# A change to a kernel

A Trainium2 kernel in Tile for eight cores. Each change is traced through the code before it is run; then its result is given, and at the end why.

## The inputs

From the reference program:

~~~python
kernel_name = 'mk_seq_preln_d1_jaxref_r8_923712'
_drawn_inputs = setup_float32
def setup_float32(seed: int=0):
    np.random.seed(seed)
    _w = jnp.asarray
    def _L0_attn_setup():
        import jax, jax.numpy as jnp
        import numpy as np
        D_MODEL = 128
        D_STATE = 16
        D_CONV = 4
        EXPAND = 2
        D_INNER = EXPAND * D_MODEL
        DT_RANK = (D_MODEL + 15) // 16
        BATCH = 2
        SEQLEN = 256
        key = jax.random.key(0)
        ks = jax.random.split(key, 8)
        s = lambda k, shape, scale: jax.random.normal(k, shape, dtype=jnp.float32) * scale
        return {'x': s(ks[0], (BATCH, SEQLEN, D_MODEL), 1.0), 'W_in': s(ks[1], (D_MODEL, 2 * D_INNER), D_MODEL ** (-0.5)), 'conv_w': s(ks[2], (D_INNER, 1, D_CONV), 0.3), 'conv_b': jnp.zeros((D_INNER,), dtype=jnp.float32), 'W_x': s(ks[3], (D_INNER, DT_RANK + 2 * D_STATE), D_INNER ** (-0.5)), 'W_dt': s(ks[4], (DT_RANK, D_INNER), 2.0 * DT_RANK ** (-0.5)), 'b_dt': s(ks[5], (D_INNER,), 0.1), 'A_log': jnp.log(jnp.tile(jnp.arange(1, D_STATE + 1, dtype=jnp.float32), (D_INNER, 1))), 'D': jnp.ones((D_INNER,), dtype=jnp.float32), 'W_out': s(ks[6], (D_INNER, D_MODEL), D_INNER ** (-0.5))}
    _L0_attn_in = _L0_attn_setup()
    def _L0_ffn_setup():
        import jax, jax.numpy as jnp
        import numpy as np
        B, T, C = (4, 256, 128)
        E, FF, TOPK = (8, 256, 2)
        key = jax.random.key(0)
        k1, k2, k3, k4 = jax.random.split(key, 4)
        s_in = 1.0 / np.sqrt(C)
        s_ff = 1.0 / np.sqrt(FF)
        return {'x': jax.random.normal(k1, (B, T, C), dtype=jnp.float32), 'gate_w': jax.random.normal(k2, (E, C), dtype=jnp.float32) * s_in, 'w1': jax.random.normal(k3, (E, FF, C), dtype=jnp.float32) * s_in, 'w2': jax.random.normal(k4, (E, C, FF), dtype=jnp.float32) * s_ff}
    _L0_ffn_in = _L0_ffn_setup()
    _d = {'L0_attn_x': _L0_attn_in['x'], 'L0_attn_W_in': _L0_attn_in['W_in'], 'L0_attn_conv_w': _L0_attn_in['conv_w'], 'L0_attn_conv_b': _L0_attn_in['conv_b'], 'L0_attn_W_x': _L0_attn_in['W_x'], 'L0_attn_W_dt': _L0_attn_in['W_dt'], 'L0_attn_b_dt': _L0_attn_in['b_dt'], 'L0_attn_A_log': _L0_attn_in['A_log'], 'L0_attn_D': _L0_attn_in['D'], 'L0_attn_W_out': _L0_attn_in['W_out'], 'L0_ffn_gate_w': _L0_ffn_in['gate_w'], 'L0_ffn_w1': _L0_ffn_in['w1'], 'L0_ffn_w2': _L0_ffn_in['w2']}
    _x0 = _d['L0_attn_x']
    _d['L0_attn_x'] = jax.random.normal(jax.random.fold_in(jax.random.key(0), 1), (32, 256, 128), dtype=_x0.dtype)
    del _x0
    return _d
def setup_float32(seed=0):
    import zlib
    import numpy as np
    out = dict(_drawn_inputs(seed))
    spreads = {'L0_attn_conv_b': (0.0, 0.1), 'L0_attn_D': (1.0, 0.2)}
    factors = {'L0_attn_b_dt': 3.332}
    for name, (base, spread) in spreads.items():
        noise = np.random.default_rng([zlib.crc32(name.encode()), seed]).standard_normal(out[name].shape)
        drawn = base * np.exp(spread * noise) if base else spread * noise
        out[name] = jnp.asarray(drawn.astype(out[name].dtype))
    for name, factor in factors.items():
        out[name] = (out[name] * factor).astype(out[name].dtype)
    return out
def setup_inputs():
    return {k: jnp.asarray(v).astype(jnp.bfloat16) for k, v in setup_float32(0).items()}
~~~

## The kernel

This version passes the check below.

~~~python
import concourse.bass as bass
import concourse.tile as tile
from concourse import mybir
from contextlib import ExitStack
F32 = mybir.dt.float32
BF = mybir.dt.bfloat16
AF = mybir.ActivationFunctionType
ALU = mybir.AluOpType
ET = mybir.EngineType
PSUM = bass.MemoryType.PSUM
NE = 8
NS = 16
UNITS = [(0, 1), (1, 1), (2, 1), (3, 1)]
def tok(ap, j):
    base = (j // 2) * 256
    return ap[:, base + j % 2:base + 256:2]
def input_shard_spec():
    return {"L0_attn_x": (("core_a", "core_b", "hbm"), None, None)}
def kernel(tc, ins, outs):
    nc = tc.nc
    out = outs[0]
    x_d = ins["L0_attn_x"]
    groups = [list(range(8))]
    nu = len(UNITS)
    with ExitStack() as es:
        cp = es.enter_context(tc.sbuf_pool(name="const", bufs=1))
        hp = es.enter_context(tc.sbuf_pool(name="head", bufs=2))
        wp = es.enter_context(tc.sbuf_pool(name="work", bufs=2))
        dp = es.enter_context(tc.tile_pool(name="dscr", bufs=1, space=bass.MemoryType.DRAM))
        pb = es.enter_context(tc.tile_pool(name="pb", bufs=3, space=PSUM))
        py = es.enter_context(tc.tile_pool(name="py", bufs=2, space=PSUM))
        pm = es.enter_context(tc.tile_pool(name="pm", bufs=3, space=PSUM))
        x_sb = {}
        for u, (s0, ns) in enumerate(UNITS):
            x_sb[u] = cp.tile([128, 2 * ns, 128], BF, name=f"x{u}")
        def load_x(u, eng):
            s0, ns = UNITS[u]
            eng.dma_start(out=x_sb[u][:].rearrange("p (s j) c -> p s (j c)", j=2),
                          in_=x_d[s0:s0 + ns, :, :].rearrange("s (p j) c -> p s (j c)", j=2))
        load_x(0, nc.sync)
        cw1 = cp.tile([1, 1024], BF, name="cw1")
        nc.scalar.dma_start(out=cw1[:], in_=ins["L0_attn_conv_w"][:, :, :].rearrange("d o k -> o (d k)"))
        w_in = cp.tile([128, 512], BF, name="w_in")
        nc.sync.dma_start(out=w_in[:], in_=ins["L0_attn_W_in"][:, :])
        a_log = cp.tile([128, 2, NS], BF, name="a_log")
        nc.scalar.dma_start(out=a_log[:], in_=ins["L0_attn_A_log"][:, :].rearrange("(j p) n -> p j n", p=128))
        smb = cp.tile([6, 128], BF, name="smb")
        for i, k in enumerate(["L0_attn_conv_b", "L0_attn_b_dt", "L0_attn_D"]):
            nc.sync.dma_start(out=smb[2 * i:2 * i + 2, :], in_=ins[k][:].rearrange("(j p) -> j p", p=128))
        load_x(1, nc.sync)
        w_x = cp.tile([128, 2, 40], BF, name="w_x")
        nc.sync.dma_start(out=w_x[:], in_=ins["L0_attn_W_x"][:, :].rearrange("(j p) n -> p j n", p=128))
        w_dt = cp.tile([8, 256], BF, name="w_dt")
        nc.sync.dma_start(out=w_dt[:], in_=ins["L0_attn_W_dt"][:, :])
        load_x(2, nc.sync)
        load_x(3, nc.sync)
        w_out = cp.tile([128, 2, 128], BF, name="w_out")
        gw = cp.tile([8, 128], BF, name="gw")
        w1 = cp.tile([128, NE, 2, 128], BF, name="w1")
        w2 = cp.tile([128, NE, 256], BF, name="w2")
        ones = cp.tile([128, 128], BF, name="ones")
        nc.vector.memset(ones[:], 1.0)
        ident = cp.tile([128, 128], BF, name="ident")
        nc.gpsimd.affine_select(out=ident[:], in_=ones[:], pattern=[[1, 128]], compare_op=ALU.is_equal,
                                fill=0.0, base=0, channel_multiplier=-1)
        mhalf = cp.tile([128, 4], F32, name="mhalf")
        nc.vector.memset(mhalf[:], -0.5)
        eps = cp.tile([128, 1], F32, name="eps")
        nc.vector.memset(eps[:], 1e-5)
        sm = cp.tile([128, 3, 2], F32, name="sm")
        negA = cp.tile([128, 2, NS], F32, name="negA")
        expA = cp.tile([128, 2, NS], F32, name="expA")
        wk = [cp.tile([128, 4, 128], BF, name=f"wk{i}") for i in range(2)]
        dD = cp.tile([128, 2, 128], BF, name="dD")
        wxT = cp.tile([8, 256], BF, name="wxT")
        wxd = cp.tile([128, 2, 256], BF, name="wxd")
        gT = cp.tile([128, 8], BF, name="gT")
        w1T = cp.tile([128, NE, 256], BF, name="w1T")
        w2T = cp.tile([128, NE, 2, 128], BF, name="w2T")
        def warm(n, w=128):
            ps = pm.tile([128, 128], F32, name="ps_w", tag="mm")
            for i in range(n):
                nc.tensor.matmul(ps[:, 0:w], lhsT=ones[:], rhs=ones[:, 0:w], start=True, stop=True)
        S = {}
        for u, (s0, ns) in enumerate(UNITS):
            S[u] = dict(ntt=2 * ns, T=256 * ns, ns=ns, s0=s0, G=2 // ns)
        clk = {"A": 0.0, "V": 0.0, "P": 0.0, "T": 0.0}
        def E(e, dur, dep=0.0):
            clk[e] = max(clk[e], dep) + dur
            return clk[e] + 0.1
        def vec(n, fast=False):
            return 0.068 + n * (0.00052 if fast else 0.00104)
        def act(n, ptr=False):
            return (0.145 if ptr else 0.055) + n * 0.00083
        def pe(n):
            return n * 0.0005
        def act_free(cost):
            if eptr[0] >= NSTEP or gcur[0] < 0:
                return clk["A"] + cost < clk["V"] + (0.6 if gcur[0] < NSTEP else 0.0)
            return eptr[0] - gcur[0] >= 7 and clk["A"] < clk["V"] + 1.0
        def copy(out_, in_, n, dep, force=None):
            if (act_free(act(n) - vec(n)) if force is None else force == "A"):
                nc.scalar.copy(out_, in_)
                return E("A", act(n), dep)
            nc.vector.tensor_copy(out_, in_)
            return E("V", vec(n), dep)
        def ln_stats(u, src, tag, on_act, dep):
            ntt = S[u]["ntt"]
            st = wp.tile([128, ntt, 6], F32, name="st", tag="st" + tag)
            mv = wp.tile([128, ntt, 2], F32, name="mv", tag="mv" + tag)
            for j in range(ntt):
                nc.vector.bn_stats(out=st[:, j, :], in_=src[:, j, :])
            for j in range(ntt):
                nc.vector.bn_aggr(out=mv[:, j, :], in_=st[:, j, :])
            t = E("V", 0.28 * ntt + 0.1, dep)
            rs = wp.tile([128, ntt], F32, name="rstd", tag="rstd" + tag)
            if on_act:
                nc.scalar.activation(out=rs[:], in_=mv[:, :, 1], func=AF.Ln, bias=eps[:])
                nc.scalar.activation(out=rs[:], in_=rs[:], func=AF.Exp, scale=-0.5)
            else:
                nc.vector.tensor_scalar(out=rs[:], in0=mv[:, :, 1], scalar1=1e-5, scalar2=None, op0=ALU.add)
                nc.gpsimd.tensor_tensor(out=rs[:], in0=rs[:], in1=mhalf[:, 0:ntt], op=ALU.pow)
                t = E("P", 1.0, E("V", 0.07))
            return mv, rs, t
        def ln_apply(u, src, dst, mv, rs, dep):
            ntt = S[u]["ntt"]
            for j in range(ntt):
                nc.vector.tensor_scalar(out=dst[:, j, :], in0=src[:, j, :], scalar1=mv[:, j, 0:1],
                                        scalar2=rs[:, j:j + 1], op0=ALU.subtract, op1=ALU.mult)
            return E("V", 0.22 * ntt, dep)
        def head_a(u):
            d = S[u]
            ntt, ns = d["ntt"], d["ns"]
            mv, rs, t = ln_stats(u, x_sb[u], "a", u == 0, 0.0)
            yield t
            xln = hp.tile([128, ntt, 128], BF, name="xln", tag="xln", bufs=2)
            t = ln_apply(u, x_sb[u], xln, mv, rs, t)
            yield t
            xT = hp.tile([128, ns, 260], BF, name=f"xT{u}", bufs=1)
            nc.gpsimd.memset(xT[:, :, 0:4], 0.0)
            ps = pm.tile([128, ns, 256], BF, name="ps_t", tag="mm")
            for j in range(ntt):
                nc.tensor.transpose(ps[:, j // 2, (j % 2) * 128:(j % 2) * 128 + 128], xln[:, j, :], ident[:])
            t = E("T", pe(128 * ntt), t)
            yield t
            nc.vector.tensor_copy(xT[:, :, 4:260].rearrange("p s (q j) -> p s j q", j=2), ps[:].rearrange("p s (j q) -> p s j q", j=2))
            d["xT"] = xT
            yield E("V", vec(256 * ns), t)
        def head_u(u):
            d = S[u]
            ntt, T, ns, xT = d["ntt"], d["T"], d["ns"], d["xT"]
            uu = d["u"] = hp.tile([128, 2, T], BF, name=f"uu{u}", bufs=1)
            for dt in range(2):
                ps = pm.tile([128, T], F32, name="ps_c", tag="mm")
                for k in range(4):
                    nc.tensor.matmul(ps[:].rearrange("p (s t) -> p s t", s=ns), lhsT=wk[dt][:, k, :],
                                     rhs=xT[:, :, 1 + k:257 + k], start=(k == 0), stop=(k == 3))
                t = E("T", pe(4 * T))
                nc.scalar.activation(out=uu[:, dt, :], in_=ps[:], func=AF.Silu, bias=sm[:, 0, dt:dt + 1])
                t = E("A", act(T, True), t)
                yield t
        def head_r(u):
            d = S[u]
            T, ns = d["T"], d["ns"]
            d["rs"] = hp.tile([128, 2, T], BF, name=f"rs{u}", bufs=1)
            for dt in range(2):
                ps = pm.tile([128, T], F32, name="ps_r", tag="mm")
                nc.tensor.matmul(ps[:].rearrange("p (s t) -> p s t", s=ns), lhsT=w_in[:, 256 + dt * 128:384 + dt * 128],
                                 rhs=d["xT"][:, :, 4:260], start=True, stop=True)
                nc.scalar.activation(out=d["rs"][:, dt, :], in_=ps[:], func=AF.Silu)
                t = E("A", act(T), E("T", pe(T)))
                yield 0.0
        def head_x(u):
            d = S[u]
            ntt, T, uu = d["ntt"], d["T"], d["u"]
            psb = pm.tile([128, ntt, NS], F32, name="ps_B", tag="mm")
            for j in range(ntt):
                for dt in range(2):
                    nc.tensor.matmul(psb[:, j, :], lhsT=tok(uu[:, dt, :], j), rhs=w_x[:, dt, 8:24],
                                     start=(dt == 0), stop=(dt == 1))
            t = E("T", 0.08 * ntt)
            ps = pm.tile([NS, T], F32, name="ps_x", tag="mm")
            for dt in range(2):
                nc.tensor.matmul(ps[:], lhsT=w_x[:, dt, 24:40], rhs=uu[:, dt, :], start=(dt == 0), stop=(dt == 1))
            t2 = E("T", pe(2 * T))
            yield t
            bt = d["bt"] = hp.tile([128, ntt, NS], BF, name=f"bt{u}", bufs=1)
            nc.vector.tensor_copy(bt[:], psb[:])
            E("V", 0.12, t)
            d["diag"] = hp.tile([128, ntt, NS, 128], BF, name=f"diag{u}", bufs=1)
            if u > 0:
                pool_q.append((u, diag_all(u, 4)))
            dbc = hp.tile([NS, T], BF, name=f"dbc{u}", bufs=1)
            t = copy(dbc[:], ps[:], T, t2, "V" if u == 0 else None)
            scr = dp.tile([NS, T], BF, name=f"scr{u}")
            nc.sync.dma_start(out=scr[:], in_=dbc[:])
            crep = d["crep"] = hp.tile([128, NS, T], BF, name=f"crep{u}", bufs=1)
            for q in range(4):
                nc.sync.dma_start(out=crep[:, 4 * q:4 * q + 4, :], in_=scr[4 * q:4 * q + 4, :].partition_broadcast(128))
            yield t
        def head_d(u):
            d = S[u]
            T, uu = d["T"], d["u"]
            dl = d["dl_"] = hp.tile([128, 2, T], BF, name=f"dl{u}", bufs=1)
            for dt in range(2):
                ps = pm.tile([128, T], F32, name="ps_d", tag="mm")
                for j in range(2):
                    nc.tensor.matmul(ps[:], lhsT=wxd[:, j, dt * 128:(dt + 1) * 128], rhs=uu[:, j, :], start=(j == 0), stop=(j == 1))
                nc.scalar.activation(out=dl[:, dt, :], in_=ps[:], func=AF.Softplus, bias=sm[:, 1, dt:dt + 1])
                t = E("A", act(T, True), E("T", pe(2 * T)))
                yield t
        def head_e(u):
            d = S[u]
            ntt, T, ns, dl = d["ntt"], d["T"], d["ns"], d["dl_"]
            du = hp.tile([128, 2, T], BF, name="du", tag="du", bufs=1)
            duT = d["duT"] = hp.tile([128, ntt, 256], BF, name=f"duT{u}", bufs=1)
            pst = pm.tile([128, ntt, 256], BF, name="ps_t2", tag="mm")
            for dt in range(2):
                if dt == 1 and u == 0:
                    warm(6)
                nc.vector.tensor_tensor(out=du[:, dt, :], in0=dl[:, dt, :], in1=d["u"][:, dt, :], op=ALU.mult)
                for j in range(ntt):
                    nc.tensor.transpose(pst[:, j, dt * 128:(dt + 1) * 128], tok(du[:, dt, :], j), ident[:])
            for s in range(ns):
                nc.vector.memset(dl[:, :, s * 256:s * 256 + 1], 1e30)
            d["dl"] = dl
            t = E("V", 2 * vec(T, True) + 0.05)
            d["t_dl"] = t
            t = E("T", pe(T * 2), t)
            yield t
            t = copy(duT[:], pst[:], 2 * T, t, "V" if u == 0 else None)
            d["t_duT"] = t
            d["yg"] = hp.tile([128, 2, T], BF, name=f"yg{u}", bufs=1)
            d["ready"] = True
            yield t
        def diag(u, n0, n1):
            d = S[u]
            for j in range(d["ntt"]):
                nc.gpsimd.affine_select(out=d["diag"][:, j, n0:n1, :], in_=d["bt"][:, j, n0:n1, None].to_broadcast([128, n1 - n0, 128]),
                                        pattern=[[0, n1 - n0], [1, 128]], compare_op=ALU.is_equal, fill=0.0, base=0,
                                        channel_multiplier=-1)
                d["t_diag"] = E("P", 0.1 + 0.122 * (n1 - n0))
                if j == d["ntt"] - 1:
                    d["ndiag"] = n1
                yield 0.0
        def diag_all(u, step):
            for n0 in range(0, NS, step):
                yield from diag(u, n0, n0 + step)
        STEPS = []
        for u in range(nu):
            for dt in range(2):
                for n in range(0, NS, S[u]["G"]):
                    STEPS.append((u, dt, n))
        NSTEP = len(STEPS)
        at_, bt_, ht_, yt = {}, {}, {}, {}
        hct = []
        ygq = []
        eptr = [0]
        def emit_exp():
            k = eptr[0]
            u, dt, n = STEPS[k]
            d = S[u]
            T, G = d["T"], d["G"]
            a = wp.tile([128, G, T], F32, name="a", tag="a", bufs=16)
            for i in range(G):
                nc.scalar.activation(out=a[:, i, :], in_=d["dl"][:, dt, :], func=AF.Exp, scale=negA[:, dt, n + i:n + i + 1])
            at_[k] = (a, E("A", G * (0.188 + 0.00083 * T), d["t_dl"]))
            eptr[0] += 1
        def emit_b(g):
            u, dt, n = STEPS[g]
            d = S[u]
            T, G = d["T"], d["G"]
            b = pb.tile([128, 512], F32, name="b", tag="b")
            for i in range(G):
                for j in range(d["ntt"]):
                    nc.tensor.matmul(tok(b[:, i * T:(i + 1) * T], j), lhsT=d["duT"][:, j, dt * 128:(dt + 1) * 128],
                                     rhs=d["diag"][:, j, n + i, :], start=True, stop=True)
            bt_[g] = (b, E("T", 0.25, max(d["t_duT"], d["t_diag"] if d["ndiag"] <= n + G else 0.0)))
        def emit_scan(g):
            h = wp.tile([128, 512], BF, name="h", tag="h", bufs=8)
            a, ta = at_.pop(g)
            b, tb = bt_.pop(g)
            nc.vector.tensor_tensor_scan(out=h[:], data0=a[:].rearrange("p g t -> p (g t)"), data1=b[:],
                                         initial=0.0, op0=ALU.mult, op1=ALU.add)
            ht_[g] = (h, E("V", 1.12, max(ta, tb)))
        def emit_hc(g):
            u, dt, n = STEPS[g]
            d = S[u]
            hc = wp.tile([128, 512], BF, name="hc", tag="hc", bufs=10)
            h, th = ht_.pop(g)
            if g < NSTEP - 3 and clk["P"] < clk["V"] + PLAG:
                eng = nc.gpsimd
                t = E("P", 1.11, th)
            else:
                eng = nc.vector
                t = E("V", 0.335, th)
            eng.tensor_tensor(out=hc[:], in0=h[:], in1=d["crep"][:, n:n + d["G"], :].rearrange("p g t -> p (g t)"), op=ALU.mult)
            hct.append((g, hc, t))
        def emit_y():
            g, hc, th = hct.pop(0)
            u, dt, n = STEPS[g]
            d = S[u]
            T, G = d["T"], d["G"]
            if n == 0:
                yt[(u, dt)] = py.tile([128, T], F32, name="y", tag="y")
            y = yt[(u, dt)]
            for i in range(G):
                nc.tensor.matmul(y[:], lhsT=ident[:], rhs=hc[:, i * T:(i + 1) * T], start=(n + i == 0), stop=False)
            t = E("T", pe(512), th)
            if n + G == NS:
                nc.tensor.matmul(y[:], lhsT=dD[:, dt, :], rhs=d["u"][:, dt, :], start=False, stop=True)
                t = E("T", pe(T))
                ygq.append((u, dt, t))
        def emit_yg():
            u, dt, t = ygq.pop(0)
            d = S[u]
            nc.vector.tensor_tensor(out=d["yg"][:, dt, :], in0=yt.pop((u, dt))[:], in1=d["rs"][:, dt, :], op=ALU.mult)
            t = E("V", vec(d["T"]), t)
            if dt == 1:
                tasks.append([t, mk_moe(u)])
        def tail_a(u):
            d = S[u]
            ntt, T = d["ntt"], d["T"]
            po = pm.tile([128, ntt, 128], F32, name="ps_o", tag="mm")
            for j in range(ntt):
                for dt in range(2):
                    nc.tensor.matmul(po[:, j, :], lhsT=tok(d["yg"][:, dt, :], j), rhs=w_out[:, dt, :],
                                     start=(dt == 0), stop=(dt == 1))
            t = E("T", pe(256 * ntt))
            yield t
            x1 = d["x1"] = hp.tile([128, ntt, 128], F32, name="x1")
            nc.vector.tensor_tensor(out=x1[:], in0=po[:], in1=x_sb[u][:], op=ALU.add)
            t = E("V", vec(128 * ntt), t)
            mv, rs, t = ln_stats(u, x1, "b", False, t)
            yield t
            xn = hp.tile([128, ntt, 128], BF, name="xn", tag="xln", bufs=2)
            t = ln_apply(u, x1, xn, mv, rs, t)
            yield t
            ps = pm.tile([128, T], BF, name="ps_t3", tag="mm")
            for j in range(ntt):
                nc.tensor.transpose(ps[:, j * 128:(j + 1) * 128], xn[:, j, :], ident[:])
            t = E("T", pe(T), t)
            yield t
            xnT = d["xnT"] = hp.tile([128, T], BF, name="xnT")
            t = copy(xnT[:], ps[:], T, t)
            yield t
            pr = pm.tile([128, ntt, NE], F32, name="ps_g", tag="mm")
            for j in range(ntt):
                nc.tensor.matmul(pr[:, j, :], lhsT=xnT[:, j * 128:(j + 1) * 128], rhs=gT[:], start=True, stop=True)
            d["pr"] = pr
            d["t_pr"] = E("T", 0.06 * ntt, t)
        def router(u):
            d = S[u]
            ntt = d["ntt"]
            sc = wp.tile([128, ntt, NE], F32, name="sc", tag="sc")
            nc.vector.tensor_copy(sc[:], d["pr"][:])
            mx = wp.tile([128, ntt, 8], F32, name="mx", tag="mx")
            rp = wp.tile([128, ntt, 8], F32, name="rp", tag="rp")
            for j in range(ntt):
                nc.vector.max(out=mx[:, j, :], in_=sc[:, j, :])
            ms = wp.tile([128, ntt], F32, name="ms", tag="ms")
            nc.vector.tensor_tensor(out=ms[:], in0=mx[:, :, 0], in1=mx[:, :, 1], op=ALU.add)
            ex = wp.tile([128, ntt, NE], F32, name="ex", tag="ex")
            nc.vector.scalar_tensor_tensor(out=ex[:], in0=ms[:, :, None].to_broadcast([128, ntt, NE]), scalar=-0.5, in1=sc[:],
                                           op0=ALU.mult, op1=ALU.add)
            nc.vector.memset(mx[:, :, 2:8], 3e38)
            d["t_ex"] = E("V", 0.4 + 0.1 * ntt, d["t_pr"])
            for j in range(ntt):
                nc.vector.match_replace(out=rp[:, j, :], in_to_replace=mx[:, j, :], in_values=sc[:, j, :], imm_value=-3e38)
            nc.vector.tensor_tensor(out=rp[:], in0=rp[:], in1=sc[:], op=ALU.not_equal)
            E("V", 0.1 + 0.15 * ntt)
            d.update(ex=ex, rp=rp)
        def gate_act(u):
            d = S[u]
            nc.scalar.activation(out=d["ex"][:], in_=d["ex"][:], func=AF.Tanh)
            d["t_ex"] = E("A", 0.2, d["t_ex"])
        def gate_fin(u):
            d = S[u]
            ex, rp = d["ex"], d["rp"]
            cw = d["cw"] = hp.tile([128, d["ntt"], NE], F32, name="cw")
            nc.vector.tensor_scalar(out=ex[:], in0=ex[:], scalar1=0.5, scalar2=0.5, op0=ALU.mult, op1=ALU.add)
            nc.vector.tensor_tensor(out=cw[:], in0=ex[:], in1=rp[:], op=ALU.mult)
            E("V", 0.25, d["t_ex"])
        def moe(u, free=False):
            d = S[u]
            ntt, T = d["ntt"], d["T"]
            ph, th = (pb, "b") if free else (pm, "mm")
            acc = py.tile([128, ntt, 128], F32, name="acc", tag="y")
            W = 2 if T == 256 else 1
            hs, pe_, ye, tt = {}, {}, {}, {}
            def up(k):
                hk = wp.tile([128, W, 2, T], BF, name="hs", tag="hs", bufs=3)
                for e in range(W * k, W * k + W):
                    hs[e] = hk[:, e - W * k, :, :]
                    for f in range(2):
                        if W == 1 or f == 0:
                            ps = ph.tile([128, W, T], F32, name="ps_h", tag=th)
                        nc.tensor.matmul(ps[:, f % W, :], lhsT=w1T[:, e, f * 128:(f + 1) * 128], rhs=d["xnT"][:], start=True, stop=True)
                        t = E("T", pe(T))
                        if W == 1:
                            nc.scalar.activation(out=hs[e][:, f, :], in_=ps[:, 0, :], func=AF.Silu)
                            tt[k] = E("A", act(T), t)
                    if W == 2:
                        nc.scalar.activation(out=hs[e], in_=ps[:], func=AF.Silu)
                        tt[k] = E("A", act(2 * T), t)
            def down(k):
                pe_[k] = pm.tile([128, ntt, W, 128], F32, name="ps_e", tag="mm")
                for w in range(W):
                    e = W * k + w
                    for j in range(ntt):
                        for f in range(2):
                            nc.tensor.matmul(pe_[k][:, j, w, :], lhsT=hs[e][:, f, j * 128:(j + 1) * 128], rhs=w2T[:, e, f, :],
                                             start=(f == 0), stop=(f == 1))
                    hs.pop(e)
                return E("T", pe(T * 2 * W), tt[k])
            def scale(k, t):
                ye[k] = wp.tile([128, ntt, W, 128], BF, name="ye", tag="ye", bufs=2)
                src = pe_.pop(k)
                if act_free(0.25 * ntt * W - 0.6):
                    for j in range(ntt):
                        for w in range(W):
                            nc.scalar.activation(out=ye[k][:, j, w, :], in_=src[:, j, w, :], func=AF.Copy, scale=d["cw"][:, j, W * k + w:W * k + w + 1])
                    return E("A", 0.25 * ntt * W, t)
                nc.vector.tensor_tensor(out=ye[k][:], in0=src[:], in1=d["cw"][:, :, W * k:W * k + W, None].to_broadcast([128, ntt, W, 128]), op=ALU.mult)
                return E("V", vec(512), t)
            K = NE // W
            up(0)
            router(u)
            gate_act(u)
            up(1)
            t = down(0)
            yield t
            gate_fin(u)
            for k in range(K):
                t = scale(k, t)
                if k + 2 < K:
                    up(k + 2)
                if k + 1 < K:
                    t2 = down(k + 1)
                yield max(t, t2) if k + 1 < K else t
                y_ = ye.pop(k)
                for w in range(W):
                    nc.tensor.matmul(acc[:], lhsT=ident[:], rhs=y_[:, :, w, :], start=(k == 0 and w == 0), stop=(k == K - 1 and w == W - 1))
                E("T", pe(512), t)
                if k + 1 < K:
                    t = t2
            ob = d["ob"] = hp.tile([128, ntt, 128], BF, name="ob")
            t = clk["T"] + 0.1
            yield t
            nc.vector.tensor_tensor(out=ob[:], in0=acc[:], in1=d["x1"][:], op=ALU.add)
            E("V", vec(128 * ntt), t)
        def send(u):
            d = S[u]
            ntt, ns, s0 = d["ntt"], d["ns"], d["s0"]
            ev = cp.tile([128, 8, ntt * 128], BF, name=f"ev{u}")
            ob = d["ob"]
            with tc.collective(replica_groups=groups, shared_outs=[ev[:]], sems=1) as cc:
                (rv,) = cc.sems
                cc.remote_dma_broadcast_einops(ev[:], ob[:].rearrange("p j c -> p (j c)"), remote_sem=rv, repeat="R p f -> S p R f")
                cc.wait_inc(rv, 16, acquire=[ev[:]])
            ov = out[:, :, :].rearrange("(r s) l c -> r s l c", r=8)
            for s in range(ns):
                nc.sync.dma_start(out=ov[:, s0 + s, :, :].rearrange("r (p j) c -> p r (j c)", j=2),
                                  in_=ev[:, :, s * 256:(s + 1) * 256])
        def setup_a():
            nc.scalar.preload_act_table_set("natural_log_exp_and_others")
        def setup_b():
            nc.scalar.activation(out=expA[:], in_=a_log[:], func=AF.Exp)
            nc.scalar.preload_act_table(AF.Silu)
        def setup_k():
            for dt in range(2):
                pc = pm.tile([128, 128, 4], F32, name="ps_cw", tag="mm")
                nc.tensor.matmul(pc[:].rearrange("p d k -> p (d k)"), lhsT=ones[0:1, :], rhs=cw1[:, dt * 512:(dt + 1) * 512], start=True, stop=True)
                nc.vector.tensor_tensor(out=wk[dt][:], in0=pc[:].rearrange("p d k -> p k d"), in1=w_in[:, None, dt * 128:(dt + 1) * 128].to_broadcast([128, 4, 128]), op=ALU.mult)
                yield 0.0
        def setup_s():
            pg = pm.tile([128, 6], BF, name="ps_sm", tag="mm")
            nc.tensor.transpose(pg[:], smb[:], ident[0:6, 0:6])
            nc.vector.tensor_copy(sm[:].rearrange("p i j -> p (i j)"), pg[:])
        def setup_x():
            pg = pm.tile([8, 256], BF, name="ps_wx", tag="mm")
            for j in range(2):
                nc.tensor.transpose(pg[:, j * 128:(j + 1) * 128], w_x[:, j, 0:8], ident[:])
            nc.vector.tensor_copy(wxT[:], pg[:])
            yield 0.0
            px = pm.tile([128, 2, 256], F32, name="ps_wxd", tag="mm")
            for j in range(2):
                nc.tensor.matmul(px[:, j, :], lhsT=wxT[:, j * 128:(j + 1) * 128], rhs=w_dt[:], start=True, stop=True)
            nc.vector.tensor_copy(wxd[:], px[:])
            yield 0.0
        def setup_c():
            nc.sync.dma_start(out=w_out[:], in_=ins["L0_attn_W_out"][:, :].rearrange("(j p) c -> p j c", p=128))
            nc.sync.dma_start(out=gw[:], in_=ins["L0_ffn_gate_w"][:, :])
            nc.sync.dma_start(out=w1[:], in_=ins["L0_ffn_w1"][:, :, :].rearrange("e (j p) c -> p e j c", p=128))
            nc.sync.dma_start(out=w2[:], in_=ins["L0_ffn_w2"][:, :, :].rearrange("e c f -> c e f"))
        def setup_w():
            pg = pm.tile([128, 8], BF, name="ps_gt", tag="mm")
            nc.tensor.transpose(pg[:], gw[:], ident[0:8, 0:8])
            nc.scalar.copy(gT[:], pg[:])
            E("A", 0.2)
            yield 0.0
            for q in range(4):
                ps = pm.tile([128, 2, 256], BF, name="ps_w1", tag="mm")
                for i in range(2):
                    for f in range(2):
                        nc.tensor.transpose(ps[:, i, f * 128:(f + 1) * 128], w1[:, 2 * q + i, f, :], ident[:])
                t = copy(w1T[:, 2 * q:2 * q + 2, :], ps[:], 512, E("T", pe(512)))
                yield t
            for q in range(4):
                ps = pm.tile([128, 2, 2, 128], BF, name="ps_w2", tag="mm")
                for i in range(2):
                    for f in range(2):
                        nc.tensor.transpose(ps[:, i, f, :], w2[:, 2 * q + i, f * 128:(f + 1) * 128], ident[:])
                t = copy(w2T[:, 2 * q:2 * q + 2, :, :], ps[:], 512, E("T", pe(512)))
                yield t
        def run(gn):
            for _ in gn:
                pass
        def table(*_):
            E("A", 1.283)
        def tail_warm(n):
            if gcur[0] >= NSTEP:
                warm(n)
        def mk_moe(u):
            last = u == nu - 1
            yield from tail_a(u)
            if u == 0:
                yield from head_a(2)
                yield from head_a(3)
            yield ("burst", 12 if u == 0 else 8)
            if u < nu - 2:
                nc.scalar.preload_act_table(AF.Silu)
                table()
            yield from moe(u, last)
            if u == 0:
                for v in (2, 3):
                    yield from head_u(v)
                    hx = head_x(v)
                    yield next(hx)
                    yield from head_r(v)
                    if v == 3:
                        table()
                    yield from hx
                yield from head_d(2)
                yield from head_d(3)
                table()
                yield "end"
                yield from head_e(2)
                yield from head_e(3)
            else:
                if u == 1:
                    table()
                yield "end"
            send(u)
        def mk_first():
            setup_c()
            yield from head_a(1)
            yield ("burst", 7)
            table()
            yield from head_r(0)
            yield from head_u(1)
            hx = head_x(1)
            yield next(hx)
            yield from head_r(1)
            table()
            yield from hx
            yield from head_d(1)
            table()
            yield "end"
            yield from head_e(1)
            while gcur[0] < 18:
                yield "wait"
            for t in setup_w():
                yield "wait"
        PLAG = 1.5
        burst = [None]
        silu_set = [False]
        gcur = [-1]
        tasks = []
        pool_q = []
        def advance(task):
            r = next(task[1], "done")
            if r == "done":
                tasks.remove(task)
                return False
            if r == "wait":
                task[0] = 0.0
                return False
            if r == "end":
                burst[0] = None
                r = 0.0
            if isinstance(r, tuple):
                task.append(r[1])
                r = 0.0
            task[0] = r
            return True
        def pump(task, now):
            while True:
                if len(task) > 2:
                    if burst[0] is None and (eptr[0] == NSTEP or eptr[0] - gcur[0] >= task[2] or "dl" not in S[STEPS[eptr[0]][0]]):
                        burst[0] = task
                        task.pop()
                    else:
                        return
                if task[0] > now:
                    return
                if not advance(task):
                    return
        def can_exp():
            return eptr[0] < NSTEP and "dl" in S[STEPS[eptr[0]][0]]
        with tc.manual_schedule(engines={ET.Activation, ET.PE, ET.DVE, ET.Pool}):
            warm(24)
            setup_a()
            ha = head_a(0)
            next(ha)
            setup_b()
            sk = setup_k()
            next(ha)
            next(sk)
            warm(8)
            next(ha)
            next(ha)
            run(sk)
            run(ha)
            setup_s()
            warm(4)
            run(head_u(0))
            run(setup_x())
            run(head_x(0))
            run(diag(0, 0, 2))
            warm(8)
            nc.vector.tensor_scalar(out=negA[:], in0=expA[:], scalar1=-1.0, scalar2=None, op0=ALU.mult)
            for dt in range(2):
                nc.vector.tensor_scalar(out=dD[:, dt, :], in0=ident[:], scalar1=sm[:, 2, dt:dt + 1], scalar2=None, op0=ALU.mult)
            run(head_d(0))
            warm(4)
            nc.scalar.preload_act_table(AF.Exp)
            run(head_e(0))
            warm(4)
            run(diag(0, 2, 4))
            for e in clk:
                clk[e] = 0.0
            S[0].update(t_dl=0.0, t_duT=0.0, t_diag=0.0, ndiag=4)
            pool_q.append((0, (x for n0 in range(4, 16, 2) for x in diag(0, n0, n0 + 2))))
            tasks.append([1.2, mk_first()])
            bptr = 0
            g = 0
            while g < NSTEP or ht_ or hct or ygq:
                gcur[0] = g
                now = clk["V"]
                if burst[0] is None:
                    while can_exp() and eptr[0] - g < 15 and (clk["A"] < now + 1.2 or eptr[0] <= g + 1):
                        emit_exp()
                if eptr[0] == NSTEP and not silu_set[0]:
                    silu_set[0] = True
                    nc.scalar.preload_act_table(AF.Silu)
                    table()
                for task in list(tasks):
                    pump(task, now)
                while pool_q and clk["P"] < now + 0.6:
                    if next(pool_q[0][1], "done") == "done":
                        pool_q.pop(0)
                while bptr < min(g + 3, NSTEP):
                    u, dt, n = STEPS[bptr]
                    if bptr > g and not S[u].get("ready"):
                        break
                    guard = 0
                    while not S[u].get("ready"):
                        for task in list(tasks):
                            pump(task, 1e9)
                        guard += 1
                        assert guard < 50
                    while S[u].get("ndiag", 0) < n + S[u]["G"]:
                        if next(pool_q[0][1], "done") == "done":
                            pool_q.pop(0)
                    emit_b(bptr)
                    bptr += 1
                if g < NSTEP:
                    while eptr[0] <= g:
                        emit_exp()
                    emit_scan(g)
                    if g - 1 >= 0:
                        emit_hc(g - 1)
                elif g - 1 in ht_:
                    emit_hc(g - 1)
                now = clk["V"]
                while hct and (hct[0][2] + 0.3 <= now or g >= NSTEP or len(hct) > 7):
                    emit_y()
                while ygq and (ygq[0][2] <= now or g >= NSTEP):
                    emit_yg()
                g += 1
            gcur[0] = NSTEP
            while tasks:
                task = min(tasks, key=lambda t: t[0])
                if len(task) > 2:
                    if burst[0] is None or burst[0] is task:
                        burst[0] = task
                        task.pop()
                    else:
                        task[0] = min(t[0] for t in tasks if t is not task) + 1e-3
                        continue
                advance(task)
~~~

## The check

Each version is built for the chip and then run in the instruction-level simulator with its race detector on. The run must end, and the outputs must be finite and agree with the reference within bounds. A version can fail by a data race, a semaphore race, a deadlock, NaN or inf, wrong values, a read of memory that it has not written, or a refusal by the build. The simulator fills memory that was never written with NaN and refuses most reads of bytes that still belong to an earlier tile. Tile gives a tile its slot at its first write; tiles of one tag take their slots in the order in which the code first writes them, while other ready work may be reordered; a deadlock over slots is found when the kernel is built.

## Change 1, to the kernel above

~~~diff
--- before.py
+++ after.py
@@ -45,12 +45,12 @@
         a_log = cp.tile([128, 2, NS], BF, name="a_log")
         nc.scalar.dma_start(out=a_log[:], in_=ins["L0_attn_A_log"][:, :].rearrange("(j p) n -> p j n", p=128))
         smb = cp.tile([6, 128], BF, name="smb")
+        w_x = cp.tile([128, 2, 40], BF, name="w_x")
+        w_dt = cp.tile([8, 256], BF, name="w_dt")
+        load_x(1, nc.sync)
         for i, k in enumerate(["L0_attn_conv_b", "L0_attn_b_dt", "L0_attn_D"]):
-            nc.sync.dma_start(out=smb[2 * i:2 * i + 2, :], in_=ins[k][:].rearrange("(j p) -> j p", p=128))
-        load_x(1, nc.sync)
-        w_x = cp.tile([128, 2, 40], BF, name="w_x")
+            nc.gpsimd.dma_start(out=smb[2 * i:2 * i + 2, :], in_=ins[k][:].rearrange("(j p) -> j p", p=128))
         nc.sync.dma_start(out=w_x[:], in_=ins["L0_attn_W_x"][:, :].rearrange("(j p) n -> p j n", p=128))
-        w_dt = cp.tile([8, 256], BF, name="w_dt")
         nc.sync.dma_start(out=w_dt[:], in_=ins["L0_attn_W_dt"][:, :])
         load_x(2, nc.sync)
         load_x(3, nc.sync)
@@ -524,37 +524,20 @@
         def mk_moe(u):
             last = u == nu - 1
             yield from tail_a(u)
-            if u == 0:
-                yield from head_a(2)
-                yield from head_a(3)
-            yield ("burst", 12 if u == 0 else 8)
+            while not done_w:
+                yield "wait"
+            yield ("burst", 8)
             if u < nu - 2:
                 nc.scalar.preload_act_table(AF.Silu)
                 table()
             yield from moe(u, last)
-            if u == 0:
-                for v in (2, 3):
-                    yield from head_u(v)
-                    hx = head_x(v)
-                    yield next(hx)
-                    yield from head_r(v)
-                    if v == 3:
-                        table()
-                    yield from hx
-                yield from head_d(2)
-                yield from head_d(3)
+            if u < nu - 2:
                 table()
-                yield "end"
-                yield from head_e(2)
-                yield from head_e(3)
-            else:
-                if u == 1:
-                    table()
-                yield "end"
+            yield "end"
             send(u)
+        done_w = []
         def mk_first():
             setup_c()
-            yield from head_a(1)
             yield ("burst", 7)
             table()
             yield from head_r(0)
@@ -568,10 +551,28 @@
             table()
             yield "end"
             yield from head_e(1)
-            while gcur[0] < 18:
-                yield "wait"
+            for v in (2, 3):
+                if "xT" not in S[v]:
+                    yield from head_a(v)
+            yield ("burst", 4)
+            table()
+            for v in (2, 3):
+                yield from head_u(v)
+                hx = head_x(v)
+                yield next(hx)
+                yield from head_r(v)
+                if v == 3:
+                    table()
+                yield from hx
+            yield from head_d(2)
+            yield from head_d(3)
+            table()
+            yield "end"
+            yield from head_e(2)
+            yield from head_e(3)
             for t in setup_w():
                 yield "wait"
+            done_w.append(1)
         PLAG = 1.5
         burst = [None]
         silu_set = [False]
@@ -624,8 +625,17 @@
             run(ha)
             setup_s()
             warm(4)
-            run(head_u(0))
-            run(setup_x())
+            h1 = head_a(1)
+            hu = head_u(0)
+            next(hu)
+            next(h1)
+            next(hu)
+            sx = setup_x()
+            next(sx)
+            next(h1)
+            run(sx)
+            run(h1)
+            run(hu)
             run(head_x(0))
             run(diag(0, 0, 2))
             warm(8)
~~~

### Trace

Step 1. The hunks in order.
(a) The `smb` loads move to `nc.gpsimd.dma_start`. The `w_x` and `w_dt` tile() calls move up, and `load_x(1)` goes before the `smb` loads.
(b) `mk_moe` drops heads 2 and 3. After `tail_a(u)` it spins on `while not done_w`, then takes burst 8.
(c) `mk_first` drops `head_a(1)` and the `gcur[0] < 18` gate. It gains heads 2 and 3 before `setup_w()`, then `done_w.append(1)`. Touched: tag "mm" (3 banks), tag "xln" (2 slots), and `gT`, `w1T`, `w2T`.
(d) The prologue interleaves `head_a(1)`, `head_u(0)` and `setup_x()`.

Step 2. Hunk (a). Is a Pool DMA legal here? The copy is plain, bf16 to bf16, DRAM to SBUF. The Trainium skill says SWDGE serves DMAs issued from GpSimd. Its reader is the transpose in `setup_s`, and Tile tracks that dependency. `w_x` and `w_dt` keep their names and their writers. This closes.

Step 3. Hunk (d). `head_a(1)` yields four times: after stats, apply, transposes and copy.
- `next(h1)` first runs stats, with `on_act` false. The pow on gpsimd reads `rs` and `mhalf`, both in SBUF, and `mhalf` is set by the earlier memset.
- The second `next(h1)` writes `xln`, the second allocation of a two-slot tag. `run(h1)` transposes and copies to `xT1`.
- "mm" tiles here: `ps_c` is read before its yield, `pg` before its yield, `px` within one trip, and `ps_t` is held over one yield with nothing in between.
`head_x(0)` reads both halves of `uu0`, emitted by the two `next(hu)`. `head_d(0)` reads `wxd` after `run(sx)`. No operand lacks a writer.

Step 4. Hunk (c), burst ownership. `mk_first` takes burst 7, "end" clears it, then it takes burst 4. `mk_moe` cannot ask for a burst before `done_w`. At g=32 at the latest, `pump(task, 1e9)` drives `mk_first` through `head_e(3)`, since "dl" is not in S[2]. The 50-trip guard is not threatened.

Step 5. PSUM slots. `tail_a(0)` leaves `pr` live until `router(0)`, which now lies behind `done_w`. With `pr` held, `head_x(2)` holds `psb` and `ps_x`, so `ps_r` finds three live banks. Does that lock up? `head_r` yields 0.0, so the copy `bt[:]` from `psb[:]` is emitted on DVE in the same pump with no scan in between. It needs only `psb`'s matmuls, which precede `ps_r` on PE. The slot then frees. A second `pr` would come from `mk_moe(1)`, which starts after hc(31) at g=32, when the heads have been forced. No slot cycle appears.

Step 6. Tag "xln": `head_a` holds one tile and `tail_a(0)` one. Two slots suffice.

Step 7. `gT`. Its only writer is `nc.scalar.copy(gT[:], pg[:])`, the first trip of `setup_w`. Its reader is in `tail_a`: `nc.tensor.matmul(pr[:, j, :], ..., rhs=gT[:], ...)`, which comes before `while not done_w`. So the wait guards `w1T` and `w2T` but not `gT`. Can the emission order put the reader first? The order comes from the clock model, so it has to be run.

Step 8. The clock, early trips. Each g costs V 1.12 for the scan, plus 0.335 when hc falls to DVE. An exp step costs A 0.80.
- g=0: A=1.6, eptr=2, V=2.02. g=1: eptr=5. g=2: eptr=6. g=4: eptr about 9.
- `eptr - g >= 7`, or eptr=16 with S[1] lacking "dl", comes about g=8 or 9.
- The burst then runs a table (1.283), `head_r(0)`, `head_u(1)`, `head_x(1)`, `head_r(1)`, a table, `head_d(1)`, a table. Its yields lie ahead of V by A's lead, so head 1 takes about seven trips and `head_e(1)` comes about g=15 or 16. At g=16 the ready check forces it anyway.

Step 9. From g=16, `mk_first`. `head_a(2)` stats end with `E("P", 1.0, ...)`. P runs up to about 2.6 ahead of V (PLAG 1.5 plus 1.11). But the forced `pump(task, 1e9)` at g=16 does not stop at these yields, so `head_a(2)` and `head_a(3)` are both emitted at g=16, up to the request for burst 4. The burst-4 section then adds to A three tables (3.85), four `head_u` halves and four `head_d` halves (2.86) and four `head_r` halves (1.07): about 7.8, or six trips. Then comes `head_e`, held over V and T yields. `setup_w` is reached about g=30, or by the forced pump at g=32.

Step 10. The same span, `mk_moe(0)`. Scan 15 is at g=15 and hc(15) at g=16. `emit_y` waits for `hct[0][2] + 0.3 <= now`, about g=18 or 19; `emit_yg` about g=19 or 20 appends the task. `tail_a(0)` then yields after `po` (one trip), after stats (two to three trips through P), after apply, after transposes and after the copy. The `pr` matmul is emitted about g=26 to 28, with no burst request before it.

Step 11. Comparing: reader about g=27, writer about g=30 to 32. `mk_first` still adds the 7.8 of ACT work. In the passing code, `setup_w` began as soon as `gcur` reached 18, so `gT` was emitted about nine trips before `pr`. That margin has gone with the removed gate and the inserted heads.

Step 12. Does Tile order the pair anyway? Dependencies follow the trace order, so a read traced before the only write gets no RAW edge; the later copy is only a write after that read. PE would take `gT` as bytes that nothing has written.

Step 13. Other weights: `w_out` is loaded by `setup_c` before `tail_a`; `w1T` and `w2T` are read in `moe`, behind `done_w`. Both close.

Step 14. Weighing: the slot suspicion closes, the prologue closes, and the `gT` read stands. It hinges on a hand-run clock with a margin of a few trips, so a late tail (past g=32) would escape it. The forecast is that the router matmul of unit 0 meets `gT` before it is written, a read of unwritten memory.

Verdict before the run: it reads memory that it has not written, or goes out of bounds (chance of passing: 17 in 100).

### Result

The version read memory that it had not written, or went out of bounds.

~~~text
concourse.bass_interp.WorkerFailure: Worker process crashed during simulation: 1 (exit code 1), 2 (exit code 1), 3 (exit code 1), 4 (exit code 1), 5 (exit code 1), 6 (exit code 1), 7 (exit code 1), 8 (exit code 1)
Worker 1 raised RuntimeError: Attempt to read data for sbuf tensor gT_156 (id: 32) accessed memory that's uninitialized
(The other workers' errors are in this exception's `raised`, and on stderr.)
~~~

## Trying a fix

Steps 7 to 12 found this fault: the message's `gT_156` is the `gT` that `tail_a(0)` reads before `setup_w` writes it. The repair must emit that copy before any `pr` matmul in `tail_a`. Placing it before `head_e(1)` makes this structural, because step 16 cannot proceed without `head_e(1)`.

~~~diff
--- before.py
+++ after.py
@@ -551,4 +551,6 @@
             table()
             yield "end"
+            sw = setup_w()
+            next(sw)
             yield from head_e(1)
             for v in (2, 3):
@@ -571,5 +573,5 @@
             yield from head_e(2)
             yield from head_e(3)
-            for t in setup_w():
+            for t in sw:
                 yield "wait"
             done_w.append(1)
~~~

Unit 1's ready check forces the `gT` copy by g=16, before `emit_hc(15)` can lead to `tail_a(0)`. Its PSUM tile is read at once, so it adds no held bank. The remaining transposes stay behind the heads and ahead of `done_w`. The risk is the late `moe(0)`: `x1` and `xnT` have two slots, so `tail_a(2)` near g=53 deadlocks if `moe(0)` has not ended. The estimate puts its end slightly earlier. Chance of passing: 68 in 100.

The patched version passed the check.

The run confirms that `gT` is written before it is read; the patched version was not run on a chip. It cures the fault, since `head_e(1)` cannot set "ready" before that trip. In return, PE and ACT meet the `gw` load ahead of `head_e(1)`. The two-slot risk for `x1` and `xnT` did not show, but the estimate near g=53 stays untested.

## Why change 1 failed

A dependency follows the order of emission, so a copy emitted after a read is no producer for it. In the first kernel `setup_w` followed `head_e(1)` once `gcur[0]` reached 18, with no later head between. That placement, rather than a gate in `tail_a`, protected the read. A chip would be harmed: in the code, PE would form the router scores from bytes never written (not run).

The trace in hindsight. The forecast was right, and by the true cause: steps 7 and 12 hold and decide the case. Steps 8 to 11 rest on hand-estimated trip numbers ("about g=27", "g=30 to 32"), which no printed output confirms; the result bears out only their order. Step 11 errs in one point: it blames the lost margin partly on the removed gate, but `while gcur[0] < 18` only held `setup_w` back, so its removal alone could not make the copy later. The inserted heads did. It also settles the doubt left in step 14, whether a late tail would escape: it did not. The slot suspicion of step 5 is not what stopped the run, and the patched version, which keeps that order of heads, passed.

To carry over. When generator tasks that emit instructions are reordered or given a new gate, list each tile's writers and check that every reader is emitted after the writers of the bytes it reads, including readers that run before the gate.
